# A change to a kernel

A Trainium2 kernel in raw Bass. Each change is traced through the code before it is run; then its result is given, and at the end why.

## The inputs

From the reference program:

~~~python
kernel_name = 'mk_flamingo_gated_d2_seqx_r4_84d505'
~~~

The reference program's inputs, by name, type and shape:

~~~text
x: float32 [2, 512, 1024]
ctx_4096: float32 [2, 1024, 1024]
g_xattn: float32 [2]
g_ffn: float32 [2]
L0_xattn_x1_scale: float32 [1]
L0_xattn_x1_zp: float32 [1]
L0_xattn_x2_scale: float32 [1]
L0_xattn_x2_zp: float32 [1]
L0_ffn_W_base: float32 [1024, 1024]
L0_ffn_b_base: float32 [1024]
L0_ffn_enc0: float32 [32, 1024]
L0_ffn_enc1: float32 [8, 1024]
L0_ffn_coefs0: float32 [3, 1024, 32]
L0_ffn_coefs1: float32 [3, 1024, 8]
L0_ffn_mask0: bool [3, 1024, 32]
L0_ffn_mask1: bool [3, 1024, 8]
L1_xattn_Wq: float32 [1536, 1024]
L1_xattn_Wk: float32 [384, 1024]
L1_xattn_Wv: float32 [384, 1024]
L1_xattn_Wo: float32 [1024, 1536]
L1_ffn_router_weight: float32 [64, 1024]
L1_ffn_router_bias: float32 [64]
L1_ffn_expert_bias: float32 [64, 1024]
~~~

## The kernel

This version passes the check below. Parts that the changes do not touch are left out, as marked.

~~~python
from contextlib import ExitStack
import concourse.bass as bass
from concourse import mybir
from concourse.alu_op_type import AluOpType as ALU
ACT = mybir.ActivationFunctionType
F32 = mybir.dt.float32
F16 = mybir.dt.float16
U8 = mybir.dt.uint8
I32 = mybir.dt.int32
AX = mybir.AxisListType.X
P = 128
D = 1024
NC = D // P
B, QL, CTX = 2, 512, 1024
NT = B * QL // P
TPB = QL // P
SL = CTX + QL
NS = SL // P
KV, G, HD = 4, 4, 96
KVD = KV * HD
QG = G * HD
NJ = QG // P
VW = 2 * HD
# ... lines 24 to 32 left out
RING = 4
# ... lines 34 to 39 left out
HSLAB = 2 * NC * P
HI, LO = 0, 1
def flamingo(nc, x_d, ctx_d, ctx_t_d, par_d, ident_d, wk_d, wv_d, wq_d, wo_d, wb_d, bb_d, ft_d,
             coef_d, mask_d, enc_d, rw_d, rb_d, eb_d, out_d):
    with ExitStack() as ctx:
        def sb(name, shape, dt):
            return ctx.enter_context(nc.sbuf_tensor(name, shape, dt))
        def sem(name):
            return ctx.enter_context(nc.semaphore(name))
        x_res = sb("x_res", [P, NT * D], F32)
        ln_t = sb("ln_t", [P, NT * HSLAB], F16)
# ... lines 51 to 67 left out
        k_out = view(region_o, 0, NJ * 2 * QL).rearrange("p (j h s) -> p j h s", j=NJ, h=2)
        v_out = view(region_o, NJ * 2 * QL, KV * 4 * VW).rearrange("p (k t w) -> p k t w", k=KV, t=4)
# ... lines 70 to 85 left out
        q_blk = view(region_q, 10752, NJ * 2 * QL).rearrange("p (j h s) -> p j h s", j=NJ, h=2)
        o_t = view(region_q, 13824, 2 * 2 * QG).rearrange("p (r h j q) -> p r h j q", r=2, h=2, j=NJ)
        v_last = view(region_q, 13824, 2 * KV * VW).rearrange("p (k t w) -> p k t w", k=KV, t=2)
        o_cast = view(region_q, 15360, 2 * QG).rearrange("p (h n) -> p h n", h=2)
# ... lines 90 to 102 left out
        y4_cast = stage[:, 2:4, :].bitcast(F16).rearrange("p r (h d) -> p r h d", h=2)
# ... lines 104 to 108 left out
        ones_h = sb("ones_h", [P, P], F16)
# ... lines 110 to 134 left out
        mscale = sb("mscale", [P, NT], F32)
        ascale = sb("ascale", [P, NT], F32)
        x_part = sb("x_part", [P, NT], F32)
        x_scale = sb("x_scale", [P, NT], F32)
        x_bias = sb("x_bias", [P, NT], F32)
        w_tok = sb("w_tok", [P, 2, 2 * NE], F16)
        w_exp = sb("w_exp", [P, 2, P], F16)
        ps = ctx.enter_context(nc.psum_tensor("ps", [P, 8, 512], F32))
        S1, Z1, S2, Z2 = 4, 5, 6, 7
        RS1, RS2, ALPHA, CC, CR, CK, TGW, D1, D2, TMP = range(10)
        k_dram = nc.dram_tensor("k_scratch", (B, 2, KVD, SL), F16).ap()
        v_dram = nc.dram_tensor("v_scratch", (B, KV, P, NS, VW), F16).ap()
        par_ld, x_ld, id_ld, small_ld, enc_ld, bb_ld, rb_ld = (
# ... lines 148 to 161 stand in the diff
        xb_ok, xc_ok = sem("xb_ok"), sem("xc_ok")
        tx_ld = [sem(f"tx_ld{r}") for r in range(2)]
        csum_step, csum_ok, cs_ready, cs_ok = (sem(n) for n in ("csum_step", "csum_ok", "cs_ready", "cs_ok"))
        f_used, u_zero, u_hi, u_lo, low_zero, enc_hi, enc_ok = (
            sem(n) for n in ("f_used", "u_zero", "u_hi", "u_lo", "low_zero", "enc_hi", "enc_ok"))
        c0_ld, w0_ld, c0_hi, w0_hi, c0_lo, w0_lo = (
            sem(n) for n in ("c0_ld", "w0_ld", "c0_hi", "w0_hi", "c0_lo", "w0_lo"))
        dl_ready, we_sum, we_hi, we_ok = (sem(n) for n in ("dl_ready", "we_sum", "we_hi", "we_ok"))
        bias_ok, xbias_ok = sem("bias_ok"), sem("xbias_ok")
        xa_ready, xa_ok = sem("xa_ready"), sem("xa_ok")
        y2_ok, y3_ok = sem("y2_ok"), sem("y3_ok")
        cast_hi, cast_lo = sem("cast_hi"), sem("cast_lo")
        turned = [sem(f"turned{r}") for r in range(4)]
# ... lines 175 to 184 left out
        o_hi_ok, o_lo_ok, wo_ready, wo_free = (sem(n) for n in ("o_hi_ok", "o_lo_ok", "wo_ready", "wo_free"))
        o_ld = [sem(f"o_ld{r}") for r in range(2)]
        y4_ok, y4_hi, y4_lo = sem("y4_ok"), sem("y4_hi"), sem("y4_lo")
# ... lines 188 to 190 left out
        turned4 = [sem(f"turned4_{r}") for r in range(2)]
# ... lines 192 to 196 left out
        def cols(t, start, n):
            return t[:, bass.ds(start, n)]
        def x_tile(i, start=0, n=D):
            return cols(x_res, i * D + start, n)
        def slab(i, h):
            return cols(ln_t, i * HSLAB + h * NC * P, NC * P)
        def batch_slabs(b):
            return cols(ln_t, b * TPB * HSLAB, TPB * HSLAB).rearrange(
                "p (t h c k) -> p t h c k", t=TPB, h=2, c=NC)
        def bank(i, n=512, m=P):
            return ps[0:m, i, 0:n]
# ... lines 208 to 211 left out
        def split_passes(a, b):
            return ((a(HI), b(HI)), (a(HI), b(LO)), (a(LO), b(HI)))
# ... lines 214 to 256 left out
        def use(m, r):
            return 16 * (m // r + 1)
        block = ctx.enter_context(nc.Block())
        @block.sync
        def _(sp):
            def ring(s, dst, src, used=None, count=0):
                if used is not None:
                    sp.wait_ge(used, count)
                sp.dma_start(dst, src).then_inc(ld[s], 16)
            def pair(s, n):
                return stage[:, s, 0:2 * n].rearrange("p (c n) -> p c n", c=2)
            def load_ctx_t(t, used=None, count=0, pieces=range(RING)):
                b, half = t // 2, t % 2
                src = ctx_t_d[b].rearrange("(c p) s -> p c s", p=P)
                for s in pieces:
                    ring(s, pair(s, QL), src[:, 2 * s:2 * s + 2, half * QL:(half + 1) * QL], used, count + s)
            def load_ctx(b, n):
                used, count = (n_done, NC * b + n - RING + 1) if n >= RING else (c_split, RING * (2 * b + 1) + n + 1)
# ... lines 275 to 288 stand in the diff
                    dst = k_dram[b, h].rearrange("(j p) s -> p j s", p=P)[:, :, CTX:SL]
                    sp.dma_start(dst, k_out[:, :, h, :]).then_inc(k4_st, 16)
            def load_w(w, w_d, s):
                cs = slice(2 * s, 2 * s + 2)
                sp.dma_start(w_land[:, w, cs, :], w_d[:, cs, :]).then_inc(w_ld[w][s], 16)
            def turn_x(i):
                sp.wait_ge(q1_ok, i + 1)
                sp.dma_start_transpose(slab(i, HI).rearrange("p (c k) -> p c k", c=NC), q1_buf[:, i % 2, :]
                                       ).then_inc(tx_ld[i % 2], 16)
            def load_ft(n, used, count):
                ring(n % RING, stage[:, n % RING, :], ft_d[:, n, :], used, count)
            chunks = ctx_t_d[0].rearrange("(c p) s -> p c s", p=P)
            sp.dma_start(stage[:, 0, 0:QL], chunks[:, 0, 0:QL]).then_inc(c0_ld, 16)
            sp.dma_start(w_land[:, 0, 0, :], wk_d[:, 0, :]).then_inc(w0_ld, 16)
            sp.dma_start(stage[:, 0, QL:2 * QL], chunks[:, 1, 0:QL]).then_inc(ld[0], 16)
            sp.dma_start(w_land[:, 0, 1, :], wk_d[:, 1, :]).then_inc(w_ld[0][0], 16)
            for s in range(1, RING):
                load_w(0, wk_d, s)
                load_ctx_t(0, pieces=(s,))
                if s == 1:
                    sp.dma_start(par[:, :], par_d).then_inc(par_ld, 16)
            for s in range(RING):
                load_w(1, wv_d, s)
            sp.dma_start(ident[:, :], ident_d).then_inc(id_ld, 16)
            for i in range(TPB):
                load_x(i)
            load_ctx_t(1, c_split, 1)
            sp.dma_start(coef, coef_d).then_inc(small_ld, 16)
            sp.dma_start(mask_words, mask_d).then_inc(small_ld, 16)
# ... lines 318 to 351 stand in the diff
            sp.wait_ge(xc_ok, NT)
            sp.dma_start(bias_rows, bb_d).then_inc(bb_ld, 16)
            def load_wq(g, s):
                sp.wait_ge(w_split, wo_n(g - 1) + s + 1 if g else 0)
                ring(s, pair(s, QG), wq_d[g * P:(g + 1) * P, 2 * s:2 * s + 2, :])
            def load_wo(g, s):
                sp.wait_ge(w_split, wq_n(g) + s + 1 if g else W_E + s + 1)
                dst = stage[:, s, 0:NJ * 256].rearrange("p (j n) -> p j n", j=NJ)
                ring(s, dst, wo_d[g * P:(g + 1) * P, :, s * 256:(s + 1) * 256])
            def load_k(t):
                g, b = t // B, t % B
                src = k_dram[b, :, g * HD:(g + 1) * HD, :].rearrange("h d s -> d h s")
# ... lines 364 to 377 left out
            def turn(n, i):
                for h, ready in ((HI, cast_hi), (LO, cast_lo)):
                    sp.wait_ge(ready, n + 1)
                    sp.dma_start_transpose(slab(i, h).rearrange("p (c k) -> p c k", c=NC), cast[:, n % 4, h, :]
# ... lines 382 to 396 left out
            sp.dma_start(v_dram[0].rearrange("k p s w -> p k s w")[:, :, CTX // P:NS, :], v_out[:, :, :, :]
# ... lines 398 to 401 left out
            for s in range(1, RING):
                c0, c1 = EB_CUTS[s - 1:s + 1]
                ring(s, stage[:, s, 0:c1 - c0], eb_d[:, c0:c1], w_split, W_WQ0 + s + 1)
            for j in range(NJ):
                load_q(0, j)
            sp.wait_ge(v_lo_ok, 5 * 4 + 2)
            sp.dma_start(v_dram[1].rearrange("k p s w -> p k s w")[:, :, CTX // P:CTX // P + 2, :], v_out[:, :, 0:2, :]
                         ).then_inc(v4_st, 16)
            sp.wait_ge(k4_st, 64)
            sp.wait_ge(v4_st, 32)
            for s in range(RING):
                load_wo(0, s)
# ... lines 414 to 427 stand in the diff
            for m in range(NU):
                t, u = m // UPS, m % UPS
                if o_at(m) is not None and m < NU - 1:
                    turn_o(o_at(m))
                if m - LAST in LOW4:
                    turn4(LOW4[m - LAST])
                if m >= PT:
                    sp.wait_ge(pv_ok, m - PT + 1)
                sp.wait_ge(exp_ok, m + 1)
                sp.dma_start_transpose(pt_hi[:, m % PT, :, :], p_hi[:, m % 2, :]).then_inc(pt_hi_ld[m % PT], 16)
                sp.wait_ge(plo_ok, m + 1)
                sp.dma_start_transpose(pt_lo[:, m % PT, :, :], p_lo[:, m % 2, :]).then_inc(pt_lo_ld[m % PT], 16)
# ... lines 440 to 468 left out
        def _(pe):
# ... lines 470 to 492 left out
            def first_keys():
# ... lines 494 to 497 left out
                key_terms((0,), LO, HI)
                pe.wait_ge(c0_lo, 1)
                key_terms((0,), HI, LO)
                for s in range(RING):
# ... lines 502 to 506 left out
                    key_terms(chunks, LO, HI)
                    pe.wait_ge(c_split, s + 1)
                    key_terms(chunks, HI, LO, last=s == RING - 1)
# ... lines 510 to 517 left out
            def column_sums(b):
# ... lines 519 to 521 left out
                for half in range(2):
                    nc.tensor.matmul(bank(6 + half), ones_h[:, :], csum[:, half * 512:(half + 1) * 512],
                                     start=True, stop=True).then_inc(cs_ready, 1)
            def keys_landed(t):
                def wait(c):
                    if c % 2 == 0:
                        pe.wait_ge(c_split, RING * t + c // 2 + 1)
                return wait
            def values_landed(c):
                if c % 2 == 0:
                    pe.wait_ge(w_split, RING + c // 2 + 1)
            def fourier(chunks):
                for c in chunks:
                    pe.wait_ge(ld[c % RING], 16 * (CY_F + c // RING + 1))
                    table = stage[:, c % RING, :].bitcast(F16).rearrange("p (h n) -> p h n", h=2)
                    for half in range(2):
                        hs = slice(half * 512, (half + 1) * 512)
                        nc.tensor.matmul(bank(half, 512, RK), w_hl[:, c, :], table[:, HI, hs],
                                         start=c == 0, stop=False, skip_group_check=True)
# ... lines 541 to 546 stand in the diff
                    first_keys()
                else:
                    project_k(t, keys_landed(t), lambda c, h: ctx_t[:, half, c, h, :])
                for tt in range(TPB):
                    if t == 3 and tt == 2:
                        pe.wait_ge(wsum_ok, 1)
                        pe.wait_ge(k_lo_ok, 4 * NJ)
                        fourier(range(RING))
# ... lines 555 to 561 stand in the diff
            def low_rank(c):
                if c == 0:
                    pe.wait_ge(enc_ok, 1)
                    pe.wait_ge(u_hi, 2)
                    pe.wait_ge(u_lo, 2)
                    pe.wait_ge(v_lo_ok, 4 * 4)
                if c == 1:
                    pe.wait_ge(cs_ok, 2 * B)
                if c >= 2:
                    pe.wait_ge(we_sum, 2 * (c - 1))
                for half in range(2):
                    out = bank((4, 6)[c % 2] + half)
                    hs = slice(half * 512, (half + 1) * 512)
# ... lines 575 to 577 left out
            def cross(i):
                pe.wait_ge(tx_ld[i % 2], use(i, 2))
# ... lines 580 to 586 left out
                for half in range(2):
                    for c in range(NC):
                        ins = nc.tensor.matmul(bank(2 * ((i + 1) % 2) + half), cols(ln_t, i * HSLAB + c * P, P),
                                               cols(q2, (i // TPB * NC + c) * D + half * 512, 512),
                                               start=c == 0, stop=c == NC - 1)
                    ins.then_inc(xa_ready, 1)
            def ffn_half(i, half):
# ... lines 594 to 597 left out
                for c in range(NC):
                    ins = passes(bank(4 + half),
                                 split_passes(lambda h: cols(ln_t, i * HSLAB + (h * NC + c) * P, P),
# ... lines 601 to 616 left out
            def latent(i):
                return lambda c, h: slab(i, h)[:, c * P:(c + 1) * P]
# ... lines 619 to 636 left out
            def q_parts(b, j):
                src = ln_t[:, b * TPB * HSLAB:(b + 1) * TPB * HSLAB].rearrange(
                    "p (t h c k) -> p t h c k", t=TPB, h=2, c=NC)
                for c in range(NC):
                    for n, (hw, hx) in enumerate(((HI, HI), (HI, LO), (LO, HI))):
                        yield c, n, wq[:, hw, c, j * P:(j + 1) * P], src[:, :, hx, c, :]
            def q_product(at, b, j, part):
                for c, n, a, x in q_parts(b, j):
                    if part is not None and c // (NC // 2) != part:
                        continue
                    ins = nc.tensor.matmul(by_tile(bank(at)), a, x,
                                           start=c == 0 and n == 0, stop=c == NC - 1 and n == 2)
                    if c == NC - 1 and n == 2:
# ... lines 650 to 656 stand in the diff
                                 j == 0, j == NJ - 1)
                ins.then_inc(wo_ready, 1)
            def scores(m):
                t, u = m // UPS, m % UPS
                b, qt, h = t % B, u // G, u % G
                if u == 0:
                    pe.wait_ge(k_ld[b], use(t, B))
                    pe.wait_ge(q_ld[b], 6 * use(t, B))
                if m >= 2:
                    pe.wait_ge(exp_ok, m - 1)
                for n, (hq, hk) in enumerate(((HI, HI), (HI, LO), (LO, HI))):
                    for sb_ in range(NSB):
                        ins = nc.tensor.matmul(bank(NSB * (m % 2) + sb_), q_head[0:HD, b, h, hq, qt * P:(qt + 1) * P],
                                               k_head[0:HD, b, hk, sb_ * 512:(sb_ + 1) * 512], start=n == 0, stop=n == 2)
                ins.then_inc(sc_ready, 1)
            def weigh(m):
                t, u = m // UPS, m % UPS
                b = t % B
                if u == 0:
                    pe.wait_ge(v_ld[b], use(t, B))
                if m > 0:
                    pe.wait_ge(o_ok, m)
                pe.wait_ge(pt_hi_ld[m % PT], use(m, PT))
                pe.wait_ge(pt_lo_ld[m % PT], use(m, PT))
                for i in range(NS):
                    nc.tensor.matmul(bank(6, VW), pt_hi[:, m % PT, i, :], v_head[:, b, i, :],
                                     start=i == 0, stop=False, skip_group_check=True)
                    ins = nc.tensor.matmul(bank(6, HD), pt_lo[:, m % PT, i, :], v_head[:, b, i, 0:HD],
                                           start=False, stop=i == NS - 1, skip_group_check=True)
                ins.then_inc(pv_ok, 1)
            pe.wait_ge(w_split, W_WQ0 + RING)
            for j in range(NJ):
                if j == 2:
                    pe.wait_ge(q_free, 1)
# ... lines 691 to 697 stand in the diff
                    ins = passes(bank(at, NE), split_passes(lambda h: slab(i, h)[:, c * P:(c + 1) * P],
                                                            lambda h: rw[:, c, h * NE:(h + 1) * NE]), c == 0, c == NC - 1)
                ins.then_inc(lg_ready, 1)
            def expert_turn(at, i):
                pe.wait_ge(wt_ok, i + 1)
                nc.tensor.transpose(wide(at, F16)[:, 0:P], w_tok[:, i % 2, :], ident_h[:, :]).then_inc(wx_ready, 1)
            def expert_mix(at, i, half):
                pe.wait_ge(wx_ok, i + 1)
                hs = slice(half * 512, (half + 1) * 512)
                nc.tensor.matmul(bank(at), w_exp[:, i % 2, :], eb_hi[:, hs], start=True, stop=False)
                nc.tensor.matmul(bank(at), w_exp[0:NE, i % 2, :], eb_lo[:, hs], start=False, stop=True
                                 ).then_inc(mix_ready, 1)
# ... lines 710 to 759 left out
            def out_last(at, k, half, js):
                for j in js:
                    ins = passes(bank(at), split_passes(lambda h: o_t[:, k % 2, h, j, :],
# ... lines 763 to 818 left out
            pe.wait_ge(wo_free, 64)
            expert_turn(3, 7)
            pe.wait_ge(fin_ok, 11)
            expert_mix(7, 6, 0)
            expert_mix(0, 6, 1)
            expert_mix(1, 7, 0)
            pe.wait_ge(fin_ok, 12)
            expert_mix(6, 7, 1)
        @block.scalar
        def _(act):
            def copy(out, in_):
                return nc.scalar.activation(out, in_, ACT.Copy)
            def affine(out, in_, scale, bias):
# ... lines 832 to 843 stand in the diff
                act.wait_ge(ln_ok, ln + i + 1)
                return affine(out, x_tile(i), cols(rstd, ln + i, 1), cols(nmr, ln + i, 1))
            def split_kv_weights(w, s):
                act.wait_ge(w_ld[w][s], 16)
                cs = slice(2 * s, 2 * s + 2)
                copy((wk, wv)[w][:, HI, cs, :], w_land[:, w, cs, :]).then_inc(w_hi, 1)
            def split_ctx(t, pieces=range(RING)):
                if t >= 2:
                    act.wait_ge(v_ready, 4 * (t - 1))
                for s in pieces:
                    act.wait_ge(ld[s], 16 * (CY_B + 4 * (t // 2) + t % 2 + 1))
                    copy(ctx_t[:, t % 2, 2 * s:2 * s + 2, HI, :],
                         stage[:, s, :].rearrange("p (c n) -> p c n", c=2)).then_inc(c_hi, 1)
# ... lines 857 to 860 left out
            def scale_x(i):
                if i >= 2:
                    act.wait_ge(q1_ok, i - 1)
                y = y_buf[:, i % 2, :]
                normalise(y, i, LN1).then_inc(y1_ok, 1)
                act.wait_ge(y1_ok, i + 1)
                affine(y, y, sc[:, RS1:RS1 + 1], par[:, Z1:Z1 + 1]).then_inc(t1_ok, 1)
            def add_beta(i):
                act.wait_ge(beta_ok, i + 1)
                nc.scalar.activation(x_tile(i), x_tile(i), ACT.Identity, bias=cols(beta, i, 1)).then_inc(xb_ok, 1)
            def column_rows(b):
                for half in range(2):
                    act.wait_ge(cs_ready, 2 * b + half + 1)
                    nc.scalar.activation(cols(region_b, b * D + half * 512, 512), bank(6 + half), ACT.Copy,
                                         scale=sc[:, CC:CC + 1]).then_inc(cs_ok, 1)
            act.wait_ge(c0_ld, 16)
            copy(ctx_t[:, 0, 0, HI, :], stage[:, 0, 0:QL]).then_inc(c0_hi, 1)
# ... lines 878 to 880 left out
            copy(ctx_t[:, 0, 1, HI, :], stage[:, 0, QL:2 * QL]).then_inc(c_hi, 1)
# ... lines 882 to 886 left out
            nc.scalar.activation(tg[:, :], par[:, 0:4], ACT.Tanh).then_inc(tanh_ok, 1)
# ... lines 888 to 893 left out
            copy(ident_h[:, :], ident[:, :]).then_inc(const_ok, 1)
            keys(0)
            split_ctx(1, (0,))
            values(0, 0)
            split_ctx(1, (1, 2))
            values(0, 1)
            split_ctx(1, (3,))
            act.wait_ge(scal_ok, 1)
            scale_x(0)
            values(0, 2)
            scale_x(1)
            values(0, 3)
            for n in range(RING):
                scale_ctx(0, n)
            scale_x(2)
# ... lines 909 to 919 stand in the diff
            split_ctx(2, (2, 3))
            add_beta(3)
            values(1, 3)
            scale_x(4)
            split_ctx(3, (0, 1))
            scale_x(5)
            split_ctx(3, (2, 3))
            act.wait_ge(wsum_step, 2)
            copy(w_hl[:, :, 0:R], w_sum[:, :, :]).then_inc(wsum_hi, 1)
            keys(2)
            values(2, 0)
            scale_ctx(1, 0)
            scale_ctx(1, 1)
            values(2, 1)
            scale_ctx(1, 2)
            scale_ctx(1, 3)
            values(2, 2)
            scale_x(6)
            values(2, 3)
# ... lines 939 to 941 left out
            scale_x(7)
# ... lines 943 to 945 left out
            keys(3)
            values(3, 0)
            add_beta(4)
            add_beta(5)
            values(3, 1)
            add_beta(6)
            values(3, 2)
            add_beta(7)
            values(3, 3)
# ... lines 955 to 990 left out
            keys(4)
            for tt in range(TPB - 1):
                values(4, tt)
            act.wait_ge(k4_st, 32)
            for j in range(NJ):
                act.wait_ge(k_ready, NJ * 5 + j + 1)
                copy(k_out[:, j, HI, :], bank(j)).then_inc(k_hi_ok, 1)
            values(4, TPB - 1)
            def wq_hi(cycle, s):
                act.wait_ge(ld[s], 16 * (cycle + 1))
                copy(wq[:, HI, 2 * s:2 * s + 2, :], stage[:, s, 0:2 * QG].rearrange("p (c n) -> p c n", c=2)
                     ).then_inc(w_hi, 1)
            def wo_hi(cycle, s):
                act.wait_ge(ld[s], 16 * (cycle + 1))
                copy(wo[:, HI, :, s * 256:(s + 1) * 256], stage[:, s, 0:NJ * 256].rearrange("p (j n) -> p j n", j=NJ)
                     ).then_inc(w_hi, 1)
            def take_q(n, at):
                act.wait_ge(q_ready, n + 1)
                t, j = n // NJ, n % NJ
                if t > 0:
                    act.wait_ge(q_ld[(t - 1) % B], 6 * use(t - 1, B))
                nc.scalar.activation(q_blk[:, j, HI, :], bank(at), ACT.Copy, scale=SCALE).then_inc(q_hi, 1)
# ... lines 1013 to 1019 stand in the diff
                wq_hi(CY_WQ0, s)
            act.wait_ge(v4_st, 16)
            values(5, 0)
            for j in range(NJ):
                take_q(j, 6 + j % 2)
            values(5, 1)
            act.wait_ge(ld[0], 16 * (CY_E + 1))
            copy(rw[:, :, 0:NE], stage[:, 0, 0:NC * NE].rearrange("p (c n) -> p c n", c=NC)).then_inc(w_hi, 1)
            for s in range(1, RING):
                c0, c1 = EB_CUTS[s - 1:s + 1]
                act.wait_ge(ld[s], 16 * (CY_E + 1))
                copy(eb_hi[:, c0:c1], stage[:, s, 0:c1 - c0]).then_inc(w_hi, 1)
# ... lines 1032 to 1038 stand in the diff
            def expert_exp(i):
                act.wait_ge(lg_ok, i + 1)
                nc.scalar.activation(logit[:, i, :], logit[:, i, :], ACT.Exp, bias=nmx[:, i:i + 1],
                                     accum_out=esum[:, i:i + 1]).then_inc(ex_ok, 1)
            def expert_weights(at, i):
                act.wait_ge(wx_ready, i + 1)
                if i >= 2:
                    act.wait_ge(mix_ready, 2 * (i - 1))
                copy(w_exp[:, i % 2, :], wide(at, F16)[:, 0:P]).then_inc(wx_ok, 1)
            def expert_scale(i):
                act.wait_ge(wt_ok, i + 1)
                affine(x_tile(i), x_tile(i), x_scale[:, i:i + 1], x_bias[:, i:i + 1]).then_inc(xs_ok, 1)
            for m in range(NU):
# ... lines 1052 to 1069 left out
                if m >= 2:
                    act.wait_ge(pt_hi_ld[(m - 2) % PT], use(m - 2, PT))
# ... lines 1072 to 1086 left out
            def take_last(n, at, k, js):
                act.wait_ge(lt_ready, n)
                act.wait_ge(wo_ready, 2 * k - 2)
                copy(o_t[:, k % 2, HI, js, :], bank(at)[:, js.start * P:js.stop * P].rearrange("p (j q) -> p j q", q=P)
# ... lines 1091 to 1100 left out
            act.wait_ge(y4_lo, 6)
            for half in range(2):
                hs = slice(half * 512, (half + 1) * 512)
                affine(y4_buf[:, 1, hs], x_tile(7, half * 512, 512), cols(rstd, LN4 + 7, 1), cols(nmr, LN4 + 7, 1)
                       ).then_inc(y7_ok, 1)
            for half in range(2):
                act.wait_ge(t7_ready, half + 1)
                copy(slab(7, HI)[:, half * 512:(half + 1) * 512], bank(half)).then_inc(t7_hi, 1)
# ... lines 1109 to 1117 left out
        def _(dve):
            def minus(out, a, b):
                return nc.vector.tensor_tensor(out, a, b, ALU.subtract)
            def stats(i, ln):
# ... lines 1122 to 1129 left out
                dve.wait_ge(bn_step, 2 * n + 2)
                nc.vector.tensor_scalar(cols(nmean, n, 1), mv[:, 0:1], -1.0, None, ALU.mult)
                nc.vector.tensor_scalar(cols(var_c, n, 1), mv[:, 1:2], EPS, None, ALU.add).then_inc(ln_var, 1)
            def keys(t):
                for j in range(NJ):
                    dve.wait_ge(k_hi_ok, NJ * t + j + 1)
                    minus(k_out[:, j, LO, :], bank(j), k_out[:, j, HI, :]).then_inc(k_lo_ok, 1)
            def values(t, tt):
                dve.wait_ge(v_hi_ok, 4 * t + tt + 1)
                minus(v_out[:, :, tt, HD:VW], bank(3 + tt % 2, KVD).rearrange("p (k d) -> p k d", k=KV),
                      v_out[:, :, tt, 0:HD]).then_inc(v_lo_ok, 1)
            def col(i):
                return sc[:, i:i + 1]
# ... lines 1143 to 1149 stand in the diff
                minus(k[:, LO, cs, :], w_land[:, w, cs, :], k[:, HI, cs, :]).then_inc(w_split, 1)
            def quant_ctx(b, n):
                s = n % RING
                dve.wait_ge(n_aff, NC * b + n + 1)
                nc.vector.tensor_scalar(stage[:, s, :], stage[:, s, :], 0.0, QMAX, ALU.max, ALU.min
                                        ).then_inc(n_clip, 1)
                dve.wait_ge(n_clip, NC * b + n + 1)
                nc.vector.tensor_scalar(cols(q2, (NC * b + n) * D, D), stage[:, s, :], MAGIC, MAGIC + MID,
                                        ALU.add, ALU.subtract).then_inc(n_done, 1)
            def quant_x(i):
                y, q = y_buf[:, i % 2, :], q1_buf[:, i % 2, :]
                dve.wait_ge(t1_ok, i + 1)
                nc.vector.tensor_scalar(y, y, 0.0, QMAX, ALU.max, ALU.min).then_inc(q1_clip, 1)
                dve.wait_ge(q1_clip, i + 1)
                if i >= 2:
                    dve.wait_ge(tx_ld[i % 2], use(i - 2, 2))
                nc.vector.tensor_scalar(q, y, MAGIC, MAGIC + MID, ALU.add, ALU.subtract).then_inc(q1_ok, 1)
                dve.wait_ge(q1_ok, i + 1)
                nc.vector.reduce_sum(cols(row_q, i, 1), q, axis=AX).then_inc(rowq_ok, 1)
                dve.wait_ge(rowq_ok, i + 1)
                nc.vector.tensor_scalar(cols(beta, i, 1), cols(row_q, i, 1), col(CR), col(CK), ALU.mult, ALU.add
                                        ).then_inc(beta_ok, 1)
            dve.wait_ge(w0_hi, 1)
            minus(wk[:, LO, 0, :], w_land[:, 0, 0, :], wk[:, HI, 0, :]).then_inc(w0_lo, 1)
            dve.wait_ge(w_hi, 1)
            minus(wk[:, LO, 1, :], w_land[:, 0, 1, :], wk[:, HI, 1, :]).then_inc(w_split, 1)
# ... lines 1176 to 1180 left out
            dve.wait_ge(tanh_ok, 1)
# ... lines 1182 to 1189 left out
            nc.vector.tensor_scalar(col(TGW), tg[:, 2:3], 1.0 / WS, None, ALU.mult).then_inc(scal_ok, 1)
            dve.wait_ge(scal_ok, 1)
            keys(0)
            dve.wait_ge(x_ld, 16 * TPB)
            stats(0, LN1)
            values(0, 0)
            stats(1, LN1)
            values(0, 1)
            stats(2, LN1)
            stats(3, LN1)
            quant_x(0)
            values(0, 2)
            quant_x(1)
            values(0, 3)
            for n in range(RING):
                quant_ctx(0, n)
            quant_x(2)
# ... lines 1207 to 1218 stand in the diff
            dve.wait_ge(small_ld, 32)
            nc.vector.tensor_tensor(coef, coef, mask, ALU.mult).then_inc(wsum_step, 1)
            dve.wait_ge(wsum_step, 1)
# ... lines 1222 to 1235 stand in the diff
            quant_x(6)
            nc.vector.memset(u_t[R2 // 2:R2, :, :], 0.0).then_inc(u_zero, 1)
            values(2, 3)
            for n in range(RING, NC):
                quant_ctx(1, n)
            dve.wait_ge(enc_hi, 1)
            minus(enc[R2:RK, 0, :], enc_f[R2:RK, :], enc[R2:RK, 1, :]).then_inc(enc_ok, 1)
            keys(3)
            quant_x(7)
            for tt in range(TPB):
                values(3, tt)
            dve.wait_ge(u_zero, 1)
# ... lines 1248 to 1269 left out
            def take_low(n, y):
                dve.wait_ge(cast_hi, n + 1)
                minus(cast[:, n % 4, LO, :], y, cast[:, n % 4, HI, :]).then_inc(cast_lo, 1)
# ... lines 1273 to 1314 left out
            keys(4)
            for tt in range(TPB - 1):
                values(4, tt)
            keys(5)
            values(4, TPB - 1)
            def split_wq(n, s):
                dve.wait_ge(w_hi, n + 1)
                minus(wq[:, LO, 2 * s:2 * s + 2, :], stage[:, s, 0:2 * QG].rearrange("p (c n) -> p c n", c=2),
                      wq[:, HI, 2 * s:2 * s + 2, :]).then_inc(w_split, 1)
            def take_low_q(n, at):
                j = n % NJ
                dve.wait_ge(q_hi, n + 1)
                nc.vector.scalar_tensor_tensor(q_blk[:, j, LO, :], bank(at), SCALE, q_blk[:, j, HI, :],
# ... lines 1328 to 1341 left out
            def take_out(m):
                k, h = m // G, m % G
                if h == 0 and k >= 2:
                    dve.wait_ge(o_hi_ok, k - 1)
                    dve.wait_ge(o_lo_ok, k - 1)
# ... lines 1347 to 1371 left out
            def choose(r, i, tiles=1):
# ... lines 1373 to 1392 left out
                nc.vector.tensor_tensor(x_bias[:, both], ascale[:, both], cols(nmr, LN4 + i, tiles), ALU.mult)
                nc.vector.tensor_tensor(x_part[:, both], ascale[:, both], cols(rstd, LN4 + i, tiles), ALU.mult
# ... lines 1395 to 1406 left out
            values(5, 0)
            for j in range(NJ):
                take_low_q(j, 6 + j % 2)
            values(5, 1)
# ... lines 1411 to 1442 left out
            def take_low_last(n, at, k, js):
                dve.wait_ge(lt_hi, n)
                minus(o_t[:, k % 2, LO, js, :], bank(at)[:, js.start * P:js.stop * P].rearrange("p (j q) -> p j q", q=P),
                      o_t[:, k % 2, HI, js, :]).then_inc(lt_lo, 1)
# ... lines 1447 to 1469 left out
            for half in range(2):
                hs = slice(half * 512, (half + 1) * 512)
                dve.wait_ge(t7_hi, half + 1)
                minus(slab(7, LO)[:, hs], bank(half), slab(7, HI)[:, hs]).then_inc(t7_lo, 1)
# ... lines 1474 to 1487 left out
        def _(pool):
            def tt(out, a, b, op):
                return nc.gpsimd.tensor_tensor(out, a, b, op)
            def deviations(i, ln):
                n = ln + i
                pool.wait_ge(ln_var, n + 1)
                tt(cols(rstd, n, 1), cols(var_c, n, 1), mhalf[:, :], ALU.pow).then_inc(ln_pow, 1)
                pool.wait_ge(ln_pow, n + 1)
                tt(cols(nmr, n, 1), cols(nmean, n, 1), cols(rstd, n, 1), ALU.mult).then_inc(ln_ok, 1)
            def split_ctx(t, pieces):
                for s in pieces:
                    pool.wait_ge(c_hi, RING * t + s + 1)
                    tt(ctx_t[:, t % 2, 2 * s:2 * s + 2, LO, :], stage[:, s, :].rearrange("p (c n) -> p c n", c=2),
                       ctx_t[:, t % 2, 2 * s:2 * s + 2, HI, :], ALU.subtract).then_inc(c_split, 1)
            def sum_chunks(b, chunks):
                for n in chunks:
                    rows = cols(q2, (NC * b + n) * D, D)
                    pool.wait_ge(n_done, NC * b + n + 1)
                    if n == 1:
                        if b > 0:
                            pool.wait_ge(cs_ready, 2 * b)
                        ins = tt(csum, cols(q2, NC * b * D, D), rows, ALU.add)
# ... lines 1510 to 1519 left out
            nc.gpsimd.memset(mhalf[:, :], -0.5).then_inc(half_ok, 1)
            nc.gpsimd.memset(enc_f, 0.0).then_inc(low_zero, 1)
            nc.gpsimd.memset(w_hl[:, :, R:R2], 0.0).then_inc(low_zero, 1)
            pool.wait_ge(half_ok, 1)
            pool.wait_ge(c0_hi, 1)
            tt(ctx_t[:, 0, 0, LO, :], stage[:, 0, 0:QL], ctx_t[:, 0, 0, HI, :], ALU.subtract).then_inc(c0_lo, 1)
            pool.wait_ge(c_hi, 1)
            tt(ctx_t[:, 0, 1, LO, :], stage[:, 0, QL:2 * QL], ctx_t[:, 0, 1, HI, :], ALU.subtract).then_inc(c_split, 1)
# ... lines 1528 to 1535 left out
            pool.wait_ge(n_done, NC)
# ... lines 1537 to 1548 left out
            for c in range(NC):
                pool.wait_ge(we_hi, c + 1)
                tt(w_eff[:, LO, c, :], stage[:, c % RING, :], w_eff[:, HI, c, :], ALU.subtract).then_inc(we_ok, 1)
# ... lines 1552 to 1566 left out
            def take_low_o(k):
                pool.wait_ge(o_hi_ok, k + 1)
                tt(o_cast[:, LO, :], o_tok[:, k % 2, :], o_cast[:, HI, :], ALU.subtract).then_inc(o_lo_ok, 1)
            def expert_low(i):
                pool.wait_ge(y4_hi, i + 1)
                tt(y4_cast[:, i % 2, LO, :], y4_buf[:, i % 2, :], y4_cast[:, i % 2, HI, :], ALU.subtract
                   ).then_inc(y4_lo, 1)
            def split_wq(n, s):
                pool.wait_ge(w_hi, n + 1)
                tt(wq[:, LO, 2 * s:2 * s + 2, :], stage[:, s, 0:2 * QG].rearrange("p (c n) -> p c n", c=2),
                   wq[:, HI, 2 * s:2 * s + 2, :], ALU.subtract).then_inc(w_split, 1)
            def split_wo(n, s):
                pool.wait_ge(w_hi, n + 1)
                cs = slice(s * 256, (s + 1) * 256)
                tt(wo[:, LO, :, cs], stage[:, s, 0:NJ * 256].rearrange("p (j n) -> p j n", j=NJ), wo[:, HI, :, cs],
                   ALU.subtract).then_inc(w_split, 1)
            def choose_rest(i):
# ... lines 1584 to 1593 left out
                tt(x_bias[:, one], ascale[:, one], cols(nmr, LN4 + i, 1), ALU.mult)
                tt(x_part[:, one], ascale[:, one], cols(rstd, LN4 + i, 1), ALU.mult).then_inc(rest_step, 1)
# ... lines 1596 to 1598 left out
            nc.gpsimd.memset(ones_f[:, :], 1.0).then_inc(half_ok, 1)
            pool.wait_ge(half_ok, 2)
            for m in range(NU):
# ... lines 1602 to 1609 left out
                if m >= 2:
                    pool.wait_ge(pt_lo_ld[(m - 2) % PT], use(m - 2, PT))
# ... lines 1612 to 1622 left out
def kernel(x, ctx_4096, g_xattn, g_ffn, L0_xattn_x1_scale, L0_xattn_x1_zp, L0_xattn_x2_scale, L0_xattn_x2_zp,
# ... lines 1624 to 1644 left out
    halves[:, LO] = table - halves[:, HI]
# ... lines 1646 to 1650 left out
    host = {
        "x": c(x.reshape(B * QL, D)),
# ... lines 1653 to 1674 left out
    out = nc.dram_tensor("out", (B * QL, D), F32, kind="ExternalOutput").ap()
    flamingo(nc, *aps, out)
    result = run_bass_kernel_spmd(nc, [{f"{name}_in": a for name, a in host.items()}], core_ids=[0])
    return result.results[0]["out"].reshape(B, QL, D)
~~~

## The check

Each version is built for the chip and then run in the instruction-level simulator with its race detector on. The run must end, and the outputs must be finite and agree with the reference within bounds. A version can fail by a data race, a semaphore race, a deadlock, NaN or inf, wrong values, a read of memory that it has not written, or a refusal by the build. The simulator fills memory that was never written with NaN and refuses most reads of bytes that still belong to an earlier tile. The race detector takes semaphore waits and drains, with what follows from them, as order. Queue order serves between TensorE's matmuls and transposes, except in the row-tile case below; on another engine it does not order a compute instruction's write after an earlier compute instruction's read, whatever the distance. It also counts as data races, when nothing orders them, two engines on one PSUM bank and 32-partition quadrant, reads included; two matmuls from different row tiles of one tiling mode into one bank and quadrant; and two Pool instructions in which different Q7 cores both read or both write the same 16 partitions, the cores being counted from each operand's start partition. A wait on an engine's compute instruction covers its earlier compute instructions. Most reads of SBUF or PSUM bytes last written under another tensor's name are refused, padding included.

## Change 1, to the kernel above

~~~diff
--- before.py
+++ after.py
@@ -148,14 +148,14 @@
             sem(n) for n in ("par_ld", "x_ld", "id_ld", "small_ld", "enc_ld", "bb_ld", "rb_ld"))
         ld = [sem(f"ld{s}") for s in range(RING)]
         w_ld = [[sem(f"{w}_ld{s}") for s in range(RING)] for w in ("wk", "wv")]
-        const_ok, half_ok, tanh_ok, scal_step, scal_ok = (sem(n) for n in ("const_ok", "half_ok", "tanh_ok", "scal_step", "scal_ok"))
+        const_ok, ones_ok, half_ok, tanh_ok, scal_step, scal_ok = (sem(n) for n in ("const_ok", "ones_ok", "half_ok", "tanh_ok", "scal_step", "scal_ok"))
         wsum_step, wsum_hi, wsum_ok = sem("wsum_step"), sem("wsum_hi"), sem("wsum_ok")
         w_hi, w_split = sem("w_hi"), sem("w_split")
         c_hi, c_split = sem("c_hi"), sem("c_split")
         n_aff, n_clip, n_done = sem("n_aff"), sem("n_clip"), sem("n_done")
         k_ready, k_hi_ok, k_lo_ok = sem("k_ready"), sem("k_hi_ok"), sem("k_lo_ok")
         v_ready, v_hi_ok, v_lo_ok = sem("v_ready"), sem("v_hi_ok"), sem("v_lo_ok")
-        kv_stored = sem("kv_stored")
+        k_stored, v_stored = sem("k_stored"), sem("v_stored")
         bn_step, bn_go, ln_var, ln_pow, ln_ok = sem("bn_step"), sem("bn_go"), sem("ln_var"), sem("ln_pow"), sem("ln_ok")
         y1_ok, t1_ok, q1_clip, q1_ok, rowq_ok, beta_ok = (
             sem(n) for n in ("y1_ok", "t1_ok", "q1_clip", "q1_ok", "rowq_ok", "beta_ok"))
@@ -275,14 +275,15 @@
                 ring(n % RING, stage[:, n % RING, :], ctx_d[b, n * P:(n + 1) * P, :], used, count)
             def load_x(i):
                 sp.dma_start(x_tile(i), x_d[i * P:(i + 1) * P, :]).then_inc(x_ld, 16)
-            def store_kv(t, b, s0):
+            def store_keys(t, b, s0):
                 sp.wait_ge(k_lo_ok, NJ * (t + 1))
                 for h in (HI, LO):
                     dst = k_dram[b, h].rearrange("(j p) s -> p j s", p=P)[:, :, s0:s0 + QL]
-                    sp.dma_start(dst, k_out[:, :, h, :]).then_inc(kv_stored, 16)
+                    sp.dma_start(dst, k_out[:, :, h, :]).then_inc(k_stored, 16)
+            def store_values(t, b, s0):
                 sp.wait_ge(v_lo_ok, 4 * (t + 1))
                 dst = v_dram[b].rearrange("k p s w -> p k s w")[:, :, s0 // P:s0 // P + 4, :]
-                sp.dma_start(dst, v_out[:, :, :, :]).then_inc(kv_stored, 16)
+                sp.dma_start(dst, v_out[:, :, :, :]).then_inc(v_stored, 16)
             def store_k(b):
                 sp.wait_ge(k_lo_ok, NJ * (5 + b))
                 for h in (HI, LO):
@@ -318,34 +319,40 @@
             sp.dma_start(rb[:, :], rb_d).then_inc(rb_ld, 16)
             for n in range(RING):
                 load_ctx(0, n)
+            store_keys(0, 0, 0)
             turn_x(0)
             turn_x(1)
+            load_ctx(0, 4)
+            store_values(0, 0, 0)
+            for n in range(RING + 1, NC):
+                load_ctx(0, n)
+            turn_x(2)
             for n in range(RING, NC):
-                load_ctx(0, n)
                 load_x(n)
-            store_kv(0, 0, 0)
+            load_ctx_t(2, n_done, RING + 1)
+            store_keys(1, 0, QL)
+            turn_x(3)
+            load_ctx_t(3, c_split, 2 * RING + 1)
+            store_values(1, 0, QL)
             sp.wait_ge(low_zero, 2)
             sp.dma_start(enc_f[0:R, :], enc_d).then_inc(enc_ld, 16)
             sp.dma_start(enc_f[R2:RK, :], enc_d).then_inc(enc_ld, 16)
-            turn_x(2)
-            load_ctx_t(2, n_done, RING + 1)
-            turn_x(3)
-            load_ctx_t(3, c_split, 2 * RING + 1)
-            store_kv(1, 0, QL)
             turn_x(4)
             for n in range(RING):
                 load_ctx(1, n)
             turn_x(5)
             for n in range(RING, NC):
                 load_ctx(1, n)
-            store_kv(2, 1, 0)
+            store_keys(2, 1, 0)
+            store_values(2, 1, 0)
             for n in range(RING):
                 load_ft(n, n_done, NC + RING + n + 1)
             turn_x(6)
             turn_x(7)
             for n in range(RING, NC):
                 load_ft(n, f_used, n - RING + 1)
-            store_kv(3, 1, QL)
+            store_keys(3, 1, QL)
+            store_values(3, 1, QL)
             for n in range(NC):
                 used, count = (f_used, RING + n + 1) if n < RING else (we_ok, n - RING + 1)
                 ring(n % RING, stage[:, n % RING, :], wb_d[n * P:(n + 1) * P, :], used, count)
@@ -414,14 +421,13 @@
             def turn_o(k):
                 if k >= 2:
                     sp.wait_ge(wo_ready, 2 * k - 2)
-                for h, ready in ((HI, o_hi_ok), (LO, o_lo_ok)):
-                    sp.wait_ge(ready, k + 1)
-                    sp.dma_start_transpose(o_t[:, k % 2, h, :, :], o_cast[:, h, :]).then_inc(o_ld[k % 2], 16)
+                sp.wait_ge(o_lo_ok, k + 1)
+                sp.dma_start_transpose(o_t[:, k % 2, :, :, :].rearrange("p h j q -> p (h j) q"),
+                                       o_cast[:, :, :].rearrange("p h n -> p (h n)")).then_inc(o_ld[k % 2], 16)
             def turn4(i):
-                for h, ready in ((HI, y4_hi), (LO, y4_lo)):
-                    sp.wait_ge(ready, i + 1)
-                    sp.dma_start_transpose(slab(i, h).rearrange("p (c k) -> p c k", c=NC), y4_cast[:, i % 2, h, :]
-                                           ).then_inc(turned4[i % 2], 16)
+                sp.wait_ge(y4_lo, i + 1)
+                sp.dma_start_transpose(cols(ln_t, i * HSLAB, HSLAB).rearrange("p (c k) -> p c k", c=2 * NC),
+                                       y4_cast[:, i % 2, :, :].rearrange("p h d -> p (h d)")).then_inc(turned4[i % 2], 16)
             def store(i):
                 sp.wait_ge(fin_ok, 2 * i + 2)
                 sp.dma_start(out_d[i * P:(i + 1) * P, :], x_tile(i)).then_inc(out_st, 16)
@@ -541,6 +547,9 @@
                         ins = nc.tensor.matmul(bank(half, 512, R), w_hl[:, c, 0:R], table[:, LO, hs],
                                                start=False, stop=c == NC - 1, skip_group_check=True)
                     ins.then_inc(f_used, 1)
+            pe.wait_ge(ones_ok, 1)
+            for n in range(32):
+                nc.tensor.matmul(bank(7, P), ones_h[:, :], ones_h[:, :], start=True, stop=True)
             for t in range(4):
                 half = t % 2
                 if t == 0:
@@ -555,7 +564,7 @@
                     project_v(t, tt, lambda c, h: ctx_t[:, half, c, h, tt * P:(tt + 1) * P],
                               values_landed if t == 0 and tt == 0 else lambda c: None)
                 if t == 2:
-                    pe.wait_ge(const_ok, 2)
+                    pe.wait_ge(const_ok, 1)
                     column_sums(0)
             column_sums(1)
             fourier(range(RING, NC))
@@ -650,7 +659,7 @@
                         ins.then_inc(q_ready, 1)
             def out_product(at, w):
                 k, half = w // 2, w % 2
-                pe.wait_ge(o_ld[k % 2], 2 * use(k, 2))
+                pe.wait_ge(o_ld[k % 2], use(k, 2))
                 for j in range(NJ):
                     ins = passes(bank(at), split_passes(lambda h: o_t[:, k % 2, h, j, :],
                                                         lambda h: wo[:, h, j, half * 512:(half + 1) * 512]),
@@ -691,7 +700,7 @@
                 q_product(6 + j % 2, 0, j, None)
             value_product(4, 1)
             def router(at, i):
-                pe.wait_ge(turned4[i % 2], 2 * use(i, 2))
+                pe.wait_ge(turned4[i % 2], use(i, 2))
                 router_last(at, i)
             def router_last(at, i):
                 for c in range(NC):
@@ -832,12 +841,14 @@
                 return nc.scalar.activation(out, in_, ACT.Identity, scale=scale, bias=bias)
             def keys(t):
                 if t > 0:
-                    act.wait_ge(kv_stored, 48 * t)
+                    act.wait_ge(k_stored, 32 * t)
                 for j in range(NJ):
                     act.wait_ge(k_ready, NJ * t + j + 1)
                     copy(k_out[:, j, HI, :], bank(j)).then_inc(k_hi_ok, 1)
             def values(t, tt):
                 act.wait_ge(v_ready, 4 * t + tt + 1)
+                if t > 0 and tt == 0:
+                    act.wait_ge(v_stored, 16 * min(t, 4))
                 copy(v_out[:, :, tt, 0:HD], bank(3 + tt % 2, KVD).rearrange("p (k d) -> p k d", k=KV)
                      ).then_inc(v_hi_ok, 1)
             def normalise(out, i, ln):
@@ -909,11 +920,11 @@
             for n in range(RING, NC):
                 scale_ctx(0, n)
             keys(1)
-            scale_x(3)
             values(1, 0)
             add_beta(0)
             add_beta(1)
             values(1, 1)
+            scale_x(3)
             split_ctx(2, (0, 1))
             add_beta(2)
             values(1, 2)
@@ -1013,7 +1024,7 @@
             def take_o(k):
                 act.wait_ge(o_ok, G * (k + 1))
                 if k > 0:
-                    act.wait_ge(o_ld[(k - 1) % 2], 2 * use(k - 1, 2))
+                    act.wait_ge(o_ld[(k - 1) % 2], use(k - 1, 2))
                 copy(o_cast[:, HI, :], o_tok[:, k % 2, :]).then_inc(o_hi_ok, 1)
             act.wait_ge(k_ready, 6 * NJ)
             for s in range(RING):
@@ -1032,7 +1043,7 @@
             def expert_norm(i):
                 if i >= 2:
                     act.wait_ge(y4_lo, i - 1)
-                    act.wait_ge(turned4[i % 2], 2 * use(i - 2, 2))
+                    act.wait_ge(turned4[i % 2], use(i - 2, 2))
                 normalise(y4_buf[:, i % 2, :], i, LN4).then_inc(y4_ok, 1)
                 act.wait_ge(y4_ok, i + 1)
                 copy(y4_cast[:, i % 2, HI, :], y4_buf[:, i % 2, :]).then_inc(y4_hi, 1)
@@ -1143,7 +1154,7 @@
             def scalar(i, out, in_, s1, s2, op0, op1=ALU.bypass):
                 nc.vector.tensor_scalar(col(out), in_, s1, s2, op0, op1).then_inc(scal_step, 1)
                 dve.wait_ge(scal_step, i + 1)
-            nc.vector.memset(ones_h[:, :], 1.0).then_inc(const_ok, 1)
+            nc.vector.memset(ones_h[:, :], 1.0).then_inc(ones_ok, 1)
             def split_kv_weights(w, s):
                 cs, k = slice(2 * s, 2 * s + 2), (wk, wv)[w]
                 dve.wait_ge(w_hi, RING * w + s + 1)
@@ -1207,12 +1218,12 @@
             for n in range(RING, NC):
                 quant_ctx(0, n)
             keys(1)
-            quant_x(3)
             values(1, 0)
+            values(1, 1)
             dve.wait_ge(x_ld, 2 * 16 * TPB)
             stats(4, LN1)
             stats(5, LN1)
-            values(1, 1)
+            quant_x(3)
             stats(6, LN1)
             stats(7, LN1)
             values(1, 2)
@@ -1222,14 +1233,14 @@
             nc.vector.reduce_sum(w_sum[:, :, :].rearrange("p c r -> p (c r)"), coef, axis=AX).then_inc(wsum_step, 1)
             values(1, 3)
             quant_x(4)
-            quant_x(5)
+            keys(2)
             dve.wait_ge(wsum_hi, 1)
             minus(w_hl[:, :, R2:RK], w_sum[:, :, :], w_hl[:, :, 0:R]).then_inc(wsum_ok, 1)
-            keys(2)
             values(2, 0)
+            quant_x(5)
+            values(2, 1)
             quant_ctx(1, 0)
             quant_ctx(1, 1)
-            values(2, 1)
             quant_ctx(1, 2)
             quant_ctx(1, 3)
             values(2, 2)
~~~

### Trace

1. Hunks, in order.
   - Semaphores: `ones_ok` is added, and `kv_stored` becomes `k_stored` and `v_stored`.
   - SP: `store_kv` is split into `store_keys` and `store_values`. The early sequence of stores, `turn_x`, `load_x`, `load_ctx_t` and the `enc_f` loads is reordered.
   - SP: `turn_o` and `turn4` each become one transpose over both halves, so `o_ld` and `turned4` gain 16 per tile instead of 32.
   - PE: 32 matmuls on `ones_h` go into bank 7 behind `ones_ok`. The wait on `const_ok` drops from 2 to 1. Waits on `o_ld` and `turned4` are halved.
   - ACT: `keys` waits on `k_stored`, `values(t,0)` on `v_stored`, and `scale_x(3)` moves behind `values(1,1)`.
   - DVE: the memset increments `ones_ok`. `quant_x(3)`, `quant_x(5)`, `keys(2)`, the `w_hl` subtraction and `values(2,1)` are reordered.

2. New matmuls. Is `ones_h` written before they read it? `nc.vector.memset(ones_h[:, :], 1.0).then_inc(ones_ok, 1)` is the first printed DVE instruction and waits for nothing; PE does `pe.wait_ge(ones_ok, 1)`. The operands are fp16 128x128 and the output is `ps[0:128, 7, 0:128]` in fp32, 512 bytes of one bank, which is legal. The next printed user of bank 7 is `column_sums(0)`, also PE, with `start=True`. By the PSUM page of the Trainium skill that first matmul clears the written bits, so nothing left by the warm-up is added. The first reader from another engine is ACT `column_rows`, after `cs_ready`. Closed.

3. `const_ok`. The remaining printed increment is ACT's copy into `ident_h`, so a wait for 1 is reachable, and a wait for 2 no longer exists in the printed lines. `column_sums` reads `ones_h`, already covered by PE's earlier `ones_ok` wait. Any other `const_ok` wait would stand in lines left out.

4. `k_out` reuse. Each `store_keys` adds 32. `keys(1)` waits 32, `keys(2)` 64, `keys(3)` 96, `keys(4)` 128, and four stores (t = 0 to 3) give exactly 128. Can a later store fill the count? `store_keys(1)` waits `k_lo_ok` 6, which follows ACT's `keys(1)`, which follows the wait for 32. The count is unambiguous. DVE's LO writes wait `k_hi_ok`, behind the same wait.

5. `v_out` reuse. `store_values` adds 16. `values(1,0)` waits 16, `values(2,0)` 32, `values(3,0)` 48, `values(4,0)` 64, and `values(5,0)` 64 again through `min(t, 4)`. `values(5,0)` additionally has `act.wait_ge(v4_st, 16)` ahead of it for the batch-0 tail store. ACT writes HI after the wait, and DVE writes LO after `v_hi_ok`. Tiles 1 to 3 follow on the same queues after that wait.

6. Did the old wait of 192 in `keys(4)` also order the scratch stores before the later reloads? Keys: `k_stored` 128 is waited for before ACT's copies, then `k_hi_ok`, then `k_lo_ok`, which SP awaits in `store_k`. Values: `v_stored` 64, then `v_hi_ok`, then `v_lo_ok`, and SP waits `v_lo_ok, 5 * 4 + 2`. Both chains reach SP. The body of `load_k` is partly left out, but the order is established before it.

7. Early SP order: can it lock? After `load_ctx(0, 0..3)`, `store_keys(0)` needs `k_lo_ok` 3, from DVE `keys(0)`, ahead of everything queued on ctx chunks. `turn_x(0)` and `turn_x(1)` need `q1_ok` 1 and 2; ACT `scale_x(0)` and `scale_x(1)` come before `scale_ctx`. `load_ctx(0,4)` needs `n_done` 1, from `quant_ctx(0,0)`, whose input is loaded. `store_values(0)` needs `v_lo_ok` 4, and `values(0,3)` precedes `quant_ctx(0,0)`. `load_ctx(0,5..7)` need `n_done` 2 to 4. `turn_x(2)` needs `q1_ok` 3; `quant_x(2)` and `scale_x(2)` need chunks 0 to 3 only. Then `load_x(4..7)` issue freely. No cycle.

8. Tile t = 1. `load_ctx_t(2)` waits `n_done` 5 to 8, and ACT and DVE finish all eight chunks before `keys(1)`. `store_keys(1)` needs `k_lo_ok` 6, and ACT `keys(1)` needs `k_stored` 32 and PE's `k_ready` 4 to 6. `turn_x(3)` needs `q1_ok` 4. DVE reaches `quant_x(3)` after `values(1,0)`, `values(1,1)`, the `x_ld` wait of 128 (eight loads, already issued) and `stats(4)`, `stats(5)`. ACT reaches `scale_x(3)` after `values(1,1)`, with `add_beta(0)` and `add_beta(1)` needing `beta_ok` 1 and 2. `values(1,0)` needs `v_stored` 16, issued in step 7. `add_beta(3)` needs `beta_ok` 4, and DVE `quant_x(3)` stands before `values(1,2)`. Consistent.

9. `load_ctx_t(3)` waits `c_split` 9 to 12. ACT splits pieces 0 and 1 after `scale_x(3)` and pieces 2 and 3 after `values(1,2)`; Pool's order for these is left out. `store_values(1)` needs `v_lo_ok` 8, whose ACT half follows `add_beta(3)`. Nothing on that path needs `load_ctx_t(3)` or `enc_ld`. The `enc_f` loads keep their `low_zero` wait.

10. Tile t = 2. `turn_x(4)` needs `q1_ok` 5, and `quant_x(4)` precedes `keys(2)` on DVE. ACT goes through `scale_x(5)`, `split_ctx(3)`, the `wsum_step` 2 wait and the `w_hl` copy, then `keys(2)`. DVE issued both `wsum_step` increments before `values(1,3)`, so ACT is not held by DVE's `keys(2)`. DVE then takes `wsum_hi`, the subtraction, `values(2,0)` and `quant_x(5)`. `turn_x(5)` sits behind only `load_ctx(1,0..3)`, whose `c_split` counts 13 to 16 come from Pool, behind ACT's earlier splits. ACT's `scale_ctx(1,0)` and `scale_ctx(1,1)` before `values(2,1)` use those loads, and DVE's `values(2,1)` now precedes `quant_ctx(1,0)`. No circle.

11. Buffer hazards of the moves. `quant_x(3)` writes `q1_buf[1]` after `tx_ld[1]` reaches 16, and `quant_x(5)` after 32, from `turn_x(1)` and `turn_x(3)`. `scale_x(3)` rewrites `y_buf[1]` after `q1_ok` 2, and `scale_x(5)` after 4. `wsum_ok` is still set before PE's `fourier` waits for it.

12. `turn_o`. The input is [128, 768] with column h*384 + j*128 + p; the output is [128, 6, 128] with block h*3 + j. `o_t` stores r, h, j, q contiguously, so (h j) merges, and block order equals column order. Is HI ready on the `o_lo_ok` wait? Pool's `take_low_o` waits `o_hi_ok` k+1 and reads HI, so yes. One +16 per tile matches `use(k, 2)` in `out_product` and `use(k - 1, 2)` in `take_o`.

13. `turn4`. [128, 2048] goes to 16 blocks; block h*8+c is column h*1024 + c*128, and `slab(i, h)` begins at i*2048 + h*1024, so the layout agrees. `y4_lo` implies `y4_hi` through `expert_low`. Waits become 16 per tile in `router` and `expert_norm`. The dtype is 2-byte and the destination SBUF, as the DMA page of the Trainium skill demands. It gives no upper width; a 1536-column transpose is already printed for `p_hi`. Any use of `o_ld` or `turned4` in lines left out cannot be tested.

14. Weighing. No printed line fails. The riskiest new access is ACT's write of `v_out` in `values(t,0)`, closed by `act.wait_ge(v_stored, 16 * min(t, 4))`. Behind it come the merged transposes, closed by their matching 16-per-tile counts. A hidden wait or a width limit is the remaining doubt. The forecast is a pass.

Verdict before the run: it passes the check (chance of passing: 87 in 100).

### Result

The version passed the check. It also gave the right result on a Trainium2 chip.

## Why change 1 passed

A near version failed with a semaphore race:

~~~text
SemaphoreRace: Activation (I-9572) increments semaphore 119:const_ok from 1 to 2 and is not ordered after PE (I-1224)'s wait for it >= 1, which can be met by DVE (I-10909) (incremented it to 1) and also by this update: on hardware the wait may pass after either.
~~~

From that version to this one:

~~~diff
--- before.py
+++ after.py
@@ -149,5 +149,5 @@
         ld = [sem(f"ld{s}") for s in range(RING)]
         w_ld = [[sem(f"{w}_ld{s}") for s in range(RING)] for w in ("wk", "wv")]
-        const_ok, half_ok, tanh_ok, scal_step, scal_ok = (sem(n) for n in ("const_ok", "half_ok", "tanh_ok", "scal_step", "scal_ok"))
+        const_ok, ones_ok, half_ok, tanh_ok, scal_step, scal_ok = (sem(n) for n in ("const_ok", "ones_ok", "half_ok", "tanh_ok", "scal_step", "scal_ok"))
         wsum_step, wsum_hi, wsum_ok = sem("wsum_step"), sem("wsum_hi"), sem("wsum_ok")
         w_hi, w_split = sem("w_hi"), sem("w_split")
@@ -548,6 +548,6 @@
                                                start=False, stop=c == NC - 1, skip_group_check=True)
                     ins.then_inc(f_used, 1)
-            pe.wait_ge(const_ok, 1)
-            for n in range(28):
+            pe.wait_ge(ones_ok, 1)
+            for n in range(32):
                 nc.tensor.matmul(bank(7, P), ones_h[:, :], ones_h[:, :], start=True, stop=True)
             for t in range(4):
@@ -565,5 +565,5 @@
                               values_landed if t == 0 and tt == 0 else lambda c: None)
                 if t == 2:
-                    pe.wait_ge(const_ok, 2)
+                    pe.wait_ge(const_ok, 1)
                     column_sums(0)
             column_sums(1)
@@ -1155,5 +1155,5 @@
                 nc.vector.tensor_scalar(col(out), in_, s1, s2, op0, op1).then_inc(scal_step, 1)
                 dve.wait_ge(scal_step, i + 1)
-            nc.vector.memset(ones_h[:, :], 1.0).then_inc(const_ok, 1)
+            nc.vector.memset(ones_h[:, :], 1.0).then_inc(ones_ok, 1)
             def split_kv_weights(w, s):
                 cs, k = slice(2 * s, 2 * s + 2), (wk, wv)[w]
~~~

The warm-up wait in front of the 32 matmuls could most easily have broken. PE needs the DVE memset of `ones_h`, and `pe.wait_ge(ones_ok, 1)` can be met only by `nc.vector.memset(ones_h[:, :], 1.0).then_inc(ones_ok, 1)`, the one printed increment of that semaphore.

The near version waited with `pe.wait_ge(const_ok, 1)` while the memset and ACT's copy into `ident_h` both incremented `const_ok`. The message names DVE's increment to 1 and ACT's from 1 to 2: ACT's is ordered neither after PE's wait nor after DVE's increment, so a wait for 1 may pass after either. If ACT's came first, PE would read `ones_h` before the memset ended (not run). The deciding rule comes from the message: a wait must not be meetable by different unordered increments.

In the kernel before the change, the printed PE wait was for 2, the sum of both increments, so neither alone could satisfy it. Now `const_ok` has only ACT's printed increment, and `pe.wait_ge(const_ok, 1)` before `column_sums(0)` is just as unambiguous.

The other new counts also hold. Four key stores of 32 make the 128 that `keys(4)` awaits, four value stores of 16 make 64, and each merged transpose adds the 16 that `use(k, 2)` and `use(i, 2)` ask for.

The trace in hindsight. The forecast was right. Steps 2 and 3 decided it: `ones_ok` orders the memset before the warm-up, and `const_ok` keeps one printed increment. They closed the reachability of the counts but did not spell out why one shared semaphore would be a race.



Step 3 left other `const_ok` waits to left-out lines, step 6 the body of `load_k`, step 9 Pool's split order, and step 13 further uses of `o_ld` and `turned4`. The pass and the right chip result show that none of these fails, and that the 768- and 2048-column transposes are accepted.

To carry over. When a wait is added for one part of a semaphore that several engines increment without order between them, check that no other increment can meet that count. Here a wait for the full sum, or a semaphore of its own for the early event, was unambiguous.
